# A change to a kernel

A Trainium2 kernel in Tile for eight cores. Each change is traced through the code before it is run; then its result is given, and at the end why.

## The inputs

From the reference program:

~~~python
kernel_name = 'mk_xattn_seq_d2_seqx_r2_cbe095'
~~~

The reference program's inputs, by name, type and shape, before any split over the cores:

~~~text
x: bfloat16 [4, 1024, 512]
ctx_1024: bfloat16 [4, 64, 512]
fside_Bx16xSxS2_0: bfloat16 [4, 16, 1024, 64]
L0_xattn_wq: bfloat16 [512, 1024]
L0_xattn_bq: bfloat16 [1024]
L0_xattn_wk: bfloat16 [512, 1024]
L0_xattn_bk: bfloat16 [1024]
L0_xattn_wv: bfloat16 [512, 1024]
L0_xattn_bv: bfloat16 [1024]
L0_xattn_wo: bfloat16 [1024, 512]
L0_xattn_bo: bfloat16 [512]
L0_xattn_ln_g: bfloat16 [512]
L0_xattn_ln_b: bfloat16 [512]
L1_xattn_ln1_g: bfloat16 [512]
L1_xattn_ln1_b: bfloat16 [512]
L1_xattn_ln2_g: bfloat16 [512]
L1_xattn_ln2_b: bfloat16 [512]
L1_xattn_ln3_g: bfloat16 [512]
L1_xattn_ln3_b: bfloat16 [512]
L1_xattn_a1_wq: bfloat16 [512, 512]
L1_xattn_a1_wk: bfloat16 [512, 512]
L1_xattn_a1_wv: bfloat16 [512, 512]
L1_xattn_a1_wo: bfloat16 [512, 512]
L1_xattn_a1_bo: bfloat16 [512]
L1_xattn_a2_wq: bfloat16 [512, 512]
L1_xattn_a2_wk: bfloat16 [512, 512]
L1_xattn_a2_wv: bfloat16 [512, 512]
L1_xattn_a2_wo: bfloat16 [512, 512]
L1_xattn_a2_bo: bfloat16 [512]
L1_xattn_ff_w1: bfloat16 [512, 4096]
L1_xattn_ff_b1: bfloat16 [4096]
L1_xattn_ff_w2: bfloat16 [2048, 512]
L1_xattn_ff_b2: bfloat16 [512]
L1_xattn_d_q1: bfloat16 [1]
L1_xattn_d_k1: bfloat16 [1]
L1_xattn_d_v1: bfloat16 [1]
L1_xattn_d_w1: bfloat16 [1]
L1_xattn_d_q2: bfloat16 [1]
L1_xattn_d_k2: bfloat16 [1]
L1_xattn_d_v2: bfloat16 [1]
L1_xattn_d_w2: bfloat16 [1]
~~~

## The kernel

This version passes the check below. Parts that the changes do not touch are left out, as marked.

~~~python
import ml_dtypes
import numpy as np
import concourse.bass as bass
import concourse.tile as tile
from concourse import mybir
from concourse.libnrt import (
    TRN2_NUM_CORES_PER_NODE,
    PhysicalAddress,
    get_dma_mask_from_physical,
    logical_to_physical_core_id,
)
A = mybir.ActivationFunctionType
O = mybir.AluOpType
D = mybir.dt
X = mybir.AxisListType.X
BF = D.bfloat16
F16 = D.float16
F32 = D.float32
I16 = D.int16
NODE = TRN2_NUM_CORES_PER_NODE
SCALE = 32 ** -0.5
SAFE = 80.0
QK_MAX = 32 * 128 * 128
IDENT, IDENT2, NEG, HOT, INDK, IND16 = 0, 128, 256, 384, 448, 450
NCON = 1474
def input_shard_spec():
    bt = ("core_a", "core_b")
    return {
        "x": (bt, "hbm", None),
        "ctx_1024": (bt, None, None),
        "fside_Bx16xSxS2_0": (bt, None, "hbm", None),
    }
def _phys(logical, odd):
    return logical_to_physical_core_id(logical, odd, trn_type="TRN2")
# ... lines 35 to 47 left out
def kernel(tc: tile.TileContext, ins: dict, outs: list) -> None:
    nc = tc.nc
    V, S, T, G = nc.vector, nc.scalar, nc.tensor, nc.gpsimd
    L0 = {k[9:]: v for k, v in ins.items() if k.startswith("L0_xattn_")}
    L1 = {k[9:]: v for k, v in ins.items() if k.startswith("L1_xattn_")}
    groups = [list(range(8))]
    ctab = nc.inline_tensor(_consts())
    ET = mybir.EngineType
    with (
# ... lines 57 to 59 left out
        tc.tile_pool(name="dr", bufs=4, space=bass.MemoryType.DRAM) as dr,
# ... lines 61 to 63 left out
    ):
        turn = [0]
        def mtile(shape, dt=F32, bank=None):
            if bank is None:
                bank = turn[0]
                turn[0] ^= 1
            return psM.tile(shape, dt, tag=f"m{bank}", name=f"m{bank}")
        def atile(shape, dt=F32):
            return psA.tile(shape, dt, tag="a", name="a")
        def stile(shape, dt=F32):
            return psS.tile(shape, dt, tag="s", name="s")
        l0p = tc.sbuf_pool(name="l0w", bufs=1)
        l0w = l0p.__enter__()
        def load(out, in_):
            nc.sync.dma_start(out=out, in_=in_)
        def load_w(pool, ap, kt, n, name):
            t = big[name] if name in big else pool.tile([128, kt, n], BF, name=name)
            load(t[:], ap[:, :].rearrange("(k p) n -> p k n", p=128))
            return t
        vrow0 = cst.tile([24, 128], BF, name="vrow0")
        vrow1 = cst.tile([56, 128], BF, name="vrow1")
        def load_vec(dst, r0, ap, n):
            load(dst[r0:r0 + n, :], ap[:].rearrange("(r e) -> r e", e=128))
        big = {}
        for nm, shp in (("wq0", [128, 4, 1024]), ("wk0", [128, 4, 1024]), ("bias", [128, 16, 4, 64]),
                        ("wv0", [128, 4, 1024]), ("wo0", [128, 8, 512]), ("q0", [128, 8, 512]), ("xT", [128, 4, 512])):
            big[nm] = l0w.tile(shp, BF, name=nm)
        x_sb = l0w.tile([128, 4, 512], BF, name="x_sb")
        con = cst.tile([128, NCON], BF, name="con")
        ctx_sb = l0w.tile([64, 512], BF, name="ctx_sb")
        load(con[:, 0:450], ctab[:, 0:450])
        load(x_sb[:], ins["x"][0].rearrange("(p t) d -> p t d", t=4))
        load_vec(vrow0, 0, L0["bq"], 8)
        load_vec(vrow0, 8, L0["bk"], 8)
        load_vec(vrow0, 16, L0["bv"], 8)
        load(ctx_sb[:], ins["ctx_1024"][0])
        wq0 = load_w(l0w, L0["wq"], 4, 1024, "wq0")
        wk0 = load_w(l0w, L0["wk"], 4, 1024, "wk0")
        bias = big["bias"]
        fs = ins["fside_Bx16xSxS2_0"][0].rearrange("h (p t) k -> p h t k", t=4)
        for hh in range(2):
            load(bias[:, 8 * hh:8 * hh + 8], fs[:, 8 * hh:8 * hh + 8])
        load(con[:, 450:], ctab[:, 450:])
        dlr = cst.tile([1, 8], BF, name="dlr")
        dkeys = ["d_q1", "d_k1", "d_v1", "d_w1", "d_q2", "d_k2", "d_v2", "d_w2"]
        def load_d(i):
            load(dlr[0:1, i:i + 1], L1[dkeys[i]][:].unsqueeze(0))
        rows = cst.tile([128, 512], BF, name="rows")
        ones = cst.tile([128, 128], BF, name="ones")
        V.memset(ones[:], 1.0)
        brow = [(ones[32 * i:32 * i + 1, :], rows[32 * i:32 * i + 1, :]) for i in range(4)]
        def load_row(i, ap):
            load(rows[32 * i:32 * i + 1, :], ap[:].unsqueeze(0))
        wv0 = load_w(l0w, L0["wv"], 4, 1024, "wv0")
        load_row(0, L0["bo"])
        load_d(0)
        wo0 = load_w(l0w, L0["wo"], 8, 512, "wo0")
        gb0 = l0w.tile([128, 2, 512], BF, name="gb0")
        load(gb0[:, 0, :], L0["ln_g"][:].partition_broadcast(128))
        load(gb0[:, 1, :], L0["ln_b"][:].partition_broadcast(128))
        load_d(1)
        w1k = load_w(l0w, L1["a1_wk"], 4, 512, "w1k")
        load_vec(vrow1, 0, L1["ln1_g"], 4)
        load_vec(vrow1, 4, L1["ln1_b"], 4)
        load_d(2)
        load_d(3)
        w1v = load_w(l0w, L1["a1_wv"], 4, 512, "w1v")
        load_vec(vrow1, 8, L1["ln2_g"], 4)
        load_vec(vrow1, 12, L1["ln2_b"], 4)
        load_d(4)
        load_d(5)
        w1q = load_w(l0w, L1["a1_wq"], 4, 512, "w1q")
        load_vec(vrow1, 16, L1["ln3_g"], 4)
        load_vec(vrow1, 20, L1["ln3_b"], 4)
        load_d(6)
        load_d(7)
        w2k = load_w(l0w, L1["a2_wk"], 4, 512, "w2k")
        load_vec(vrow1, 24, L1["ff_b1"], 32)
        load_row(1, L1["a1_bo"])
        load_row(2, L1["a2_bo"])
        load_row(3, L1["ff_b2"])
        w2v = load_w(l0w, L1["a2_wv"], 4, 512, "w2v")
        w2o = load_w(l0w, L1["a2_wo"], 4, 512, "w2o")
        w2q = load_w(act, L1["a2_wq"], 4, 512, "w2q")
        w1o = load_w(act, L1["a1_wo"], 4, 512, "w1o")
        ident = con[:, IDENT:IDENT + 128]
        ident2 = con[:, IDENT2:IDENT2 + 128]
        negid = con[:, NEG:NEG + 128]
        indk = con[:, INDK:INDK + 2]
        ind16 = con[0:16, IND16:IND16 + 1024]
        def rstd_of(mv, eps):
            t = wk.tile([128, 8], F32, name="lnt", bufs=6)
            v, w, a = t[:, 0:1], t[:, 1:2], t[:, 3:4]
            ti = wk.tile([128, 2], D.int32, name="lni", bufs=6)
# ... lines 158 to 168 left out
        def rstd_n(var, eps, n):
            t = wk.tile([128, 5, n], F32, name="lnt2", bufs=4)
            ti = wk.tile([128, 2, n], D.int32, name="lni2", bufs=4)
# ... lines 172 to 184 left out
        def ln_stats(src, eps):
            st = wk.tile([128, 6], F32, name="st", bufs=6)
            V.bn_stats(st[:], src)
            mv = wk.tile([128, 2], F32, name="mv", bufs=6)
            V.bn_aggr(mv[:], st[:])
            return mv[:, 0:1], rstd_of(mv, eps)
        def transpose_aff(dst, src, nt, gcol, bcol, on_act=False, mt=None):
            p = (mt or mtile)([128, 4, nt, 128], BF)
            for d in range(4):
                for i in range(nt):
                    T.transpose(p[:, d, i, :], src[:, i, 128 * d:128 * d + 128], ident)
            for d in range(4):
                o, i_ = dst[:, d, 0:128 * nt], p[:, d].rearrange("p i q -> p (i q)")
                g, b = vec1[:, gcol + d:gcol + d + 1], vec1[:, bcol + d:bcol + d + 1]
                if on_act and d % 2:
                    S.activation(o, i_, A.Identity, bias=b, scale=g)
                else:
                    V.tensor_scalar(o, i_, g, b, op0=O.mult, op1=O.add)
        def quant(dst, src, i, on_act):
            shp = list(src.shape)
            n = int(np.prod(shp[1:]))
            q = wk.tile([shp[0], n], I16, name="q16", tag="q16", bufs=3)
            qv = q[:] if len(shp) == 2 else q[:].rearrange("p (a b) -> p a b", a=shp[1])
            if on_act:
                S.activation(qv, src, A.Identity, scale=inv[0:shp[0], i:i + 1])
            else:
                V.tensor_scalar(qv, src, inv[0:shp[0], i:i + 1], None, op0=O.mult)
            V.tensor_scalar(dst, qv, 127.0, -128.0, op0=O.min, op1=O.max)
        def bias_row(p, i, **kw):
            T.matmul(p, brow[i][0], brow[i][1], **kw)
        xT = big["xT"]
        n1 = l0w.tile([128, 4, 512], BF, name="n1")
        V.memset(n1[:, 0, :], 0.0)
        p = stile([128, 512])
        for i in range(8):
            T.matmul(p[:], n1[:, 0, 0:128], n1[:, 0, :], start=True, stop=True)
        for t in range(4):
            p = mtile([128, 4, 128], BF)
# ... lines 223 to 227 left out
        vec0 = cst.tile([128, 24], F32, name="vec0")
        V.tensor_copy(vec0[:], pv[:])
        bk8 = cst.tile([128, 8], F32, name="bk8")
        V.tensor_scalar(bk8[:], vec0[:, 8:16], 0.125, None, op0=O.mult)
        ctxT = cst.tile([128, 4, 64], BF, name="ctxT")
# ... lines 233 to 236 left out
        kbd = l0w.tile([128, 8, 128], BF, name="kbd")
        vbd = l0w.tile([128, 8, 128], BF, name="vbd")
        k2bd = act.tile([128, 4, 256], BF, name="k2bd")
        v2bd = l0w.tile([128, 4, 128], BF, name="v2bd")
        Oslow = act.tile([128, 4, 512], BF, name="Oslow")
# ... lines 242 to 244 left out
        def l0_q(c):
            p = atile([128, 512])
            for k in range(4):
                T.matmul(p[:], wq0[:, k, 128 * c:128 * c + 128], xT[:, k, :], start=k == 0, stop=k == 3)
            S.activation(q0[:, c, :], p[:], A.Identity, bias=vec0[:, c:c + 1])
        def ctx_proj(w, nch, p):
            for c in range(nch):
                for k in range(4):
                    T.matmul(p[:, c, :], w[:, k, 128 * c:128 * c + 128], ctxT[:, k, :], start=k == 0, stop=k == 3)
            return p
# ... lines 255 to 263 left out
        VW0 = l0w.tile([128, 8, 512], BF, name="VW0")
        def l0_values():
            p = ctx_proj(wv0, 8, mtile([128, 8, 64], bank=0))
            for j in range(2):
                sl = slice(64 * j, 64 * j + 64)
                V.tensor_tensor(vbd[sl, :, sl], p[sl, :, :], vec0[sl, 16:24].unsqueeze(2).to_broadcast([64, 8, 64]),
                                op=O.add)
            for c in range(8):
                p = atile([128, 512])
                T.matmul(p[:], vbd[:, c, :], wo0[:, c, :], start=True, stop=True)
                S.copy(VW0[:, c, :], p[:])
        vec1 = cst.tile([128, 56], F32, name="vec1")
        dl = cst.tile([128, 8], F32, name="dl")
        inv = cst.tile([128, 9], F32, name="inv")
        der = cst.tile([128, 7], F32, name="der")
        unsafe = cst.tile([1, 2], D.int32, name="unsafe")
        hot = cst.tile([128, 64], BF, name="hot")
        def scalars():
            pv = mtile([128, 56], BF, bank=1)
            T.transpose(pv[:], vrow1[:], ident[0:56, 0:56])
            V.tensor_copy(vec1[:], pv[:])
            pd = mtile([128, 8], bank=1)
            T.matmul(pd[:], ones[0:1, :], dlr[:], start=True, stop=True)
            V.tensor_copy(dl[:], pd[:])
            V.reciprocal(inv[:, 0:8], dl[:])
            for i in range(2):
                V.scalar_tensor_tensor(der[:, 2 * i:2 * i + 1], dl[:, 4 * i:4 * i + 1], SCALE,
                                       dl[:, 4 * i + 1:4 * i + 2], op0=O.mult, op1=O.mult)
                V.tensor_tensor(der[:, 2 * i + 1:2 * i + 2], dl[:, 4 * i + 2:4 * i + 3],
                                dl[:, 4 * i + 3:4 * i + 4], op=O.mult)
            V.tensor_scalar(der[:, 4:5], der[:, 1:2], float(2 ** 24), None, op0=O.mult)
            flg = cst.tile([128, 5], F32, name="flg")
            V.tensor_scalar(flg[:, 2:3], dl[:, 3:4], 1 / 255.4, None, op0=O.is_ge)
            for i in range(2):
                V.tensor_tensor(flg[:, 0:1], der[:, 2 * i:2 * i + 1], der[:, 2 * i:2 * i + 1], op=O.mult)
                V.tensor_scalar(flg[:, 3 + i:4 + i], flg[:, 0:1], (SAFE / QK_MAX) ** 2, None, op0=O.is_le)
            V.tensor_tensor(flg[:, 3:4], flg[:, 3:4], flg[:, 2:3], op=O.mult)
            V.tensor_scalar(unsafe[:], flg[0:1, 3:5], -1.0, 1.0, op0=O.mult, op1=O.add)
            V.tensor_tensor(der[:, 6:7], der[:, 2:3], flg[:, 4:5], op=O.mult)
            V.tensor_tensor(der[:, 5:6], der[:, 0:1], flg[:, 3:4], op=O.mult)
            V.tensor_scalar(inv[:, 8:9], dl[:, 3:4], -1.0, flg[:, 3:4], op0=O.add, op1=O.mult)
            V.tensor_scalar(inv[:, 8:9], inv[:, 8:9], 1.0, None, op0=O.add)
            V.tensor_scalar(hot[:], con[:, HOT:HOT + 64], inv[:, 8:9], None, op0=O.mult)
        x1 = act.tile([128, 4, 512], BF, name="x1")
        kvo = [act.tile([128, 2, 1024], BF, name=f"kvo{i}") for i in range(2)]
        kvp = [act.tile([128, 2, 1024], BF, name=f"kvp{i}") for i in range(2)]
        Qbd = [act.tile([128, 4, 4, 256], BF, name=f"Qbd{i}") for i in range(2)]
        for z in Qbd:
            G.memset(z[:], 0.0)
        st0 = [{} for _ in range(4)]
        def l0_scores(t):
            s = stile([128, 16, 64])
            sf = s[:].rearrange("p h k -> p (h k)")
            for n in range(2):
                T.matmul(sf[:, 512 * n:512 * n + 512], ident2, bias[:, 8 * n:8 * n + 8, t, :], start=True, stop=False)
                for c in range(4 * n, 4 * n + 4):
                    T.matmul(sf[:, 128 * c:128 * c + 128], q0[:, c, 128 * t:128 * t + 128], kbd[:, c, :],
                             start=False, stop=c == 4 * n + 3)
            mx = wk.tile([128, 16], BF, name="mx")
            V.tensor_reduce(mx[:], s[:], axis=X, op=O.max)
            st0[t].update(s=s, sf=sf, mx=mx)
        def l0_softmax(t):
            s, sf, mx = st0[t]["s"], st0[t]["sf"], st0[t]["mx"]
            pm = mtile([16, 128], bank=1)
            T.matmul(pm[:], mx[:], negid, start=True, stop=True)
            nm = wk.tile([16, 128], BF, name="nm")
            S.copy(nm[:], pm[:])
            for n in range(2):
                T.matmul(sf[:, 512 * n:512 * n + 512], nm[:], ind16[:, 512 * n:512 * n + 512], start=False, stop=True,
                         skip_group_check=True)
            e = l0w.tile([128, 16, 64], BF, name="e0", bufs=2)
            S.activation(e[:], s[:], A.Exp)
            sm = wk.tile([128, 16], F32, name="sm")
            V.tensor_reduce(sm[:], e[:], axis=X, op=O.add)
            rs = wk.tile([128, 16], F32, name="rs")
            V.reciprocal(rs[:], sm[:])
            pn = l0w.tile([128, 16, 64], BF, name="pn", bufs=2)
            G.tensor_tensor(pn[:], e[:], rs[:].unsqueeze(2).to_broadcast([128, 16, 64]), op=O.mult)
            st0[t]["pn"] = pn
        def l0_out(t):
            pnf = st0[t]["pn"][:].rearrange("p h k -> p (h k)")
            pt = mtile([128, 8, 128], BF, bank=0)
            for c in range(8):
                T.transpose(pt[:, c, :], pnf[:, 128 * c:128 * c + 128], ident)
            PT = l0w.tile([128, 8, 128], BF, name="PT", bufs=2)
            S.copy(PT[:], pt[:])
            p = atile([128, 512])
            T.matmul(p[:], ident, x_sb[:, t, :], start=True, stop=False)
            bias_row(p[:], 0, start=False, stop=False)
            for c in range(8):
                T.matmul(p[:], PT[:, c, :], VW0[:, c, :], start=False, stop=c == 7)
            st0[t]["p"] = p
        def l0_norm(hf):
            ts_ = (2 * hf, 2 * hf + 1)
            mv = wk.tile([128, 2, 2], F32, name="mvn", bufs=4)
            us = []
            for i, t in enumerate(ts_):
                p = st0[t]["p"]
                st = wk.tile([128, 6], F32, name="st", bufs=6)
                V.bn_stats(st[:], p[:])
                V.bn_aggr(mv[:, :, i], st[:])
                u = l0w.tile([128, 512], F32, name="u", bufs=2)
                V.scalar_tensor_tensor(u[:], p[:], mv[:, 0, i:i + 1], gb0[:, 0, :], op0=O.subtract, op1=O.mult)
                us.append(u)
            r = rstd_n(mv[:, 1, :], 1e-6, 2)
            mv = wk.tile([128, 2, 2], F32, name="mvn", bufs=4)
            for i, t in enumerate(ts_):
                V.scalar_tensor_tensor(x1[:, t, :], us[i][:], r[:, i:i + 1], gb0[:, 1, :], op0=O.mult, op1=O.add)
                st = wk.tile([128, 6], F32, name="st", bufs=6)
                V.bn_stats(st[:], x1[:, t, :])
                V.bn_aggr(mv[:, :, i], st[:])
            r = rstd_n(mv[:, 1, :], 1e-5, 2)
            for i, t in enumerate(ts_):
                V.tensor_scalar(n1[:, t, :], x1[:, t, :], mv[:, 0, i:i + 1], r[:, i:i + 1], op0=O.subtract, op1=O.mult)
        def proj_q(w, src, dst, i, wd, on_act, mt=None):
            n = 512 // wd
            for gp in range(4 // n):
                p = (mt or mtile)([128, n, wd])
                for gi in range(n):
                    g = n * gp + gi
                    for k in range(4):
                        T.matmul(p[:, gi, :], w[:, k, 128 * g:128 * g + 128], src[:, k, 0:wd], start=k == 0, stop=k == 3)
                quant(dst(gp), p[:].rearrange("p a b -> p (a b)"), i, on_act)
        def quant_big(dst, src, i):
            for h in range(2):
                sl = slice(512 * h, 512 * h + 512)
                quant(dst[:, sl], src[:, sl], i, True)
        def qkv_half(hf):
            hT = l0w.tile([128, 4, 256], BF, name="hT", bufs=2)
            transpose_aff(hT, n1[:, 2 * hf:2 * hf + 2, :], 2, 0, 4, True, mt=lambda *a: mtile(*a, bank=1))
            kv = kvo[hf]
            p = stile([128, 4, 256])
            for g in range(4):
                for k in range(4):
                    T.matmul(p[:, g, :], w1k[:, k, 128 * g:128 * g + 128], hT[:, k, :], start=k == 0, stop=k == 3)
            quant_big(kv[:, 0, :], p[:].rearrange("p a b -> p (a b)"), 1)
            p = stile([128, 2, 512])
            for i in range(2):
                for k in range(4):
                    T.matmul(p[:, i, :], hT[:, k, 128 * i:128 * i + 128], w1v[:, k, :], start=k == 0, stop=k == 3)
            quant_big(kv[:, 1, :].bitcast(F16), p[:].rearrange("p a b -> p (a b)"), 2)
            with tc.collective(replica_groups=groups, shared_outs=[kvp[hf][:]], sems=1,
                               alternate_barrier_sems=True) as cc:
                for arm in tc.SwitchCoreId([ET.Pool], n=4 * NODE):
                    odd = arm.node_id_4 & 1
                    me, peer = _phys(arm.logical, odd), _phys(arm.logical ^ 1, odd)
                    pa = PhysicalAddress.from_phys(peer)
                    mask = get_dma_mask_from_physical(me, peer)
                    assert mask == 0xFFFF
                    cc.remote_dma(kvp[hf][:].rearrange("p a b -> p (a b)"), kv[:].rearrange("p a b -> p (a b)"),
                                  remote_sem=cc.sems[0], pid=pa.pnc, routing_id=pa.rid, dma_engine_mask=mask)
                cc.wait_inc(cc.sems[0], 16, acquire=[kvp[hf][:]])
            st0[hf]["hT"] = hT
        def q_half(hf):
            p = stile([128, 4, 256])
            for g in range(4):
                for k in range(4):
                    T.matmul(p[:, g, :], w1q[:, k, 128 * g:128 * g + 128], st0[hf]["hT"][:, k, :],
                             start=k == 0, stop=k == 3)
            for gp in range(2):
                q = wk.tile([128, 2, 256], I16, name="q16", tag="q16", bufs=3)
                S.activation(q[:], p[:, 2 * gp:2 * gp + 2, :], A.Identity, scale=inv[:, 0:1])
                for j in range(4):
                    sl = slice(32 * j, 32 * j + 32)
                    V.tensor_scalar(Qbd[hf][sl, 2 * gp:2 * gp + 2, j, :], q[sl, :, :], 127.0, -128.0, op0=O.min, op1=O.max)
        VW2 = act.tile([128, 8, 512], BF, name="VW2")
        def cross_kv():
            k2 = l0w.tile([128, 4, 64], BF, name="k2")
            quant(k2[:], ctx_proj(w2k, 4, mtile([128, 4, 64]))[:], 5, True)
            v2 = l0w.tile([128, 4, 64], BF, name="v2")
            quant(v2[:], ctx_proj(w2v, 4, mtile([128, 4, 64]))[:], 6, True)
            for rb in range(4):
                sl = slice(32 * rb, 32 * rb + 32)
                G.tensor_copy(k2bd[sl, :, 64 * rb:64 * rb + 64], k2[sl, :, :])
                G.tensor_copy(v2bd[sl, :, 64 * (rb % 2):64 * (rb % 2) + 64], v2[sl, :, :])
            for g in range(4):
                for i in range(2):
                    p = atile([128, 512])
                    sl = slice(64 * i, 64 * i + 64)
                    T.matmul(p[:], v2bd[sl, g, :], w2o[sl, g, :], start=True, stop=True)
                    V.tensor_scalar(VW2[:, 2 * g + i, :], p[:], der[:, 3:4], None, op0=O.mult)
        l0_scores(0)
        l0_scores(1)
        l0_softmax(0)
        l0_values()
        l0_softmax(1)
        l0_scores(2)
        l0_out(0)
        l0_softmax(2)
        l0_scores(3)
        l0_out(1)
        l0_softmax(3)
        l0_norm(0)
        l0_out(2)
        scalars()
        l0_out(3)
        qkv_half(0)
        l0_norm(1)
        q_half(0)
        qkv_half(1)
        q_half(1)
        cross_kv()
        l0p.__exit__(None, None, None)
        ffp = tc.sbuf_pool(name="ffw", bufs=1, reuse_waits="tile")
        ffw = ffp.__enter__()
        pieces = [(0,), (1,), (2,), (3,)]
        w1 = ffw.tile([128, 4, 4096], BF, name="w1")
        w2 = ffw.tile([128, 16, 512], BF, name="w2")
        OTs = [ffw.tile([128, 4, 128 * len(tl)], BF, name=f"OT{i}") for i, tl in enumerate(pieces)]
        w1v_ = L1["ff_w1"][:, :].rearrange("(k p) n -> p k n", p=128)
        w2v_ = L1["ff_w2"][:, :].rearrange("(k p) n -> p k n", p=128)
        ffloads = []
        for c in (2048, 2560, 3072, 3584, 0, 512, 1024, 1536):
# ... lines 477 to 479 left out
        for f in ffloads:
            load(*f)
        kvs = [kvo[0], kvo[1], kvp[0], kvp[1]]
        rv, rv2 = [nc.values_load(unsafe[:, i:i + 1], engines=[ET.PE, ET.Activation, ET.DVE], min_val=0, max_val=1,
                                  skip_runtime_bounds_check_because="1 - a product of comparison results is 0 or 1")
                   for i in range(2)]
        def self_attn_true_max():
            for t in range(4):
                hf, c0 = t // 2, 128 * (t % 2)
                for g in range(4):
                    o = atile([128, 128])
                    for j in range(4):
                        sl = slice(32 * j, 32 * j + 32)
                        s = stile([128, 1024])
                        for cp in range(4):
                            T.matmul(s[:, 256 * cp:256 * cp + 256], Qbd[hf][sl, g, j, c0:c0 + 128],
                                     kvs[cp][sl, 0, 256 * g:256 * g + 256], start=True, stop=True)
                        m = wk.tile([128, 4], F32, name="smx")
                        V.tensor_reduce(m[:, 0:1], s[:], axis=X, op=O.max)
                        V.tensor_scalar(m[:, 1:2], m[:, 0:1], der[:, 0:1], -1.0, op0=O.mult, op1=O.mult)
                        e = ffw.tile([128, 1024], BF, name="se", tag="E", bufs=6)
                        S.activation(e[:], s[:], A.Exp, scale=der[:, 0:1], bias=m[:, 1:2], accum_out=m[:, 2:3])
                        V.reciprocal(m[:, 3:4], m[:, 2:3])
                        V.tensor_tensor(m[:, 3:4], m[:, 3:4], inv[:, 3:4], op=O.mult)
                        q = ffw.tile([128, 1024], I16, name="sq", tag="E", bufs=6)
                        V.tensor_scalar(q[:], e[:], m[:, 3:4], 255.0, op0=O.mult, op1=O.min)
                        P = ffw.tile([128, 1024], BF, name="sp", tag="E", bufs=6)
                        V.tensor_scalar(P[:], q[:], 0.0, None, op0=O.max)
                        pt = mtile([128, 8, 128], BF)
                        for c in range(8):
                            T.transpose(pt[:, c, :], P[:, 128 * c:128 * c + 128], ident)
                        PT = ffw.tile([128, 8, 128], F16, name="spt", tag="E", bufs=6)
                        V.tensor_copy(PT[:], pt[:])
                        for c in range(8):
                            v0 = 512 * (c % 2) + 32 * (4 * g + j)
                            T.matmul(o[sl, :], kvs[c // 2][:, 1, v0:v0 + 32].bitcast(F16), PT[:, c, :],
                                     start=c == 0, stop=c == 7)
                    V.tensor_scalar(Oslow[:, g, 128 * t:128 * t + 128], o[:], der[:, 1:2], None, op0=O.mult)
        with tc.If(rv > 0):
            self_attn_true_max()
        class Unit:
            def __init__(u, pi, g):
                u.pi, u.g, u.t = pi, g, pieces[pi][0]
                u.fast = pi == 3 and g > 1
            def scores(u, i):
                if i == 0:
                    u.E = ffw.tile([128, 8, 4, 128], BF, name="E", tag="E", bufs=6)
                s = stile([128, 2, 4, 128])
                q0_ = 128 * (u.t % 2)
                for ci in range(2):
                    k0 = 256 * u.g + 128 * ci
                    T.matmul(s[:, ci].rearrange("p j q -> p (j q)"), kvs[i][:, 0, k0:k0 + 128],
                             Qbd[u.t // 2][:, u.g, :, q0_:q0_ + 128], start=True, stop=True)
                S.activation(u.E[:, 2 * i:2 * i + 2], s[:], A.Exp, scale=der[:, 5:6])
            def sums(u, i):
                if i == 0:
                    u.su = atile([128, 64])
                for c in (2 * i, 2 * i + 1):
                    for b in range(2):
                        for j in range(4):
                            T.matmul(u.su[32 * j:32 * j + 32, :], hot[:, 32 * b:32 * b + 32],
                                     u.E[:, c, j, 64 * b:64 * b + 64], start=c == 0 and b == 0, stop=c == 7 and b == 1)
            def recips(u):
                u.rb = wk.tile([128, 64], BF, name="rb", bufs=3)
                with nc.allow_low_precision(reason="the weights are rounded to integers next"):
                    V.reciprocal(u.rb[:], u.su[:])
                u.R = ffw.tile([128, 4, 128], BF, name="R", tag="R", bufs=4)
                if not u.fast:
                    rd = dr.tile([128, 64], BF, name="rd")
                    load(rd[:], u.rb[:])
                    load(u.R[:], rd[:].rearrange("(j d) q -> j (d q)", d=32)[:, 0:128].partition_broadcast(128))
            def spread(u):
                p = mtile([128, 4, 128])
                for b in range(2):
                    for j in range(4):
                        r = IDENT + 32 * j + b
                        T.matmul(p[:, j, 64 * b:64 * b + 64], con[:, r:r + 1].to_broadcast([128, 128]), u.rb[:],
                                 start=True, stop=True)
                S.copy(u.R[:], p[:])
            def weights(u):
                for cp in (3, 0, 1, 2):
                    e = u.E[:, 2 * cp:2 * cp + 2]
                    on_pool = cp == 3 and not u.fast
                    (G if on_pool else V).tensor_tensor(e.bitcast(I16), e, u.R[:].unsqueeze(1)
                                                        .to_broadcast([128, 2, 4, 128]), op=O.mult)
# ... lines 565 to 579 left out
        def finish(ps, xout, nout):
            nt = len(ps)
            mv = wk.tile([128, 2, nt], F32, name="mvn", bufs=4)
            for i in range(nt):
                S.copy(xout[:, i, :], ps[i][:])
                st = wk.tile([128, 6], F32, name="st", bufs=6)
                V.bn_stats(st[:], ps[i][:])
                V.bn_aggr(mv[:, :, i], st[:])
            r = rstd_n(mv[:, 1, :], 1e-5, nt)
            for i in range(nt):
                V.tensor_scalar(nout[:, i, :], xout[:, i, :], mv[:, 0, i:i + 1], r[:, i:i + 1],
                                op0=O.subtract, op1=O.mult)
        res = {}
        gat = []
        def front(pi):
# ... lines 595 to 598 left out
            x2 = act.tile([128, nt, 512], BF, name="xh", tag="xh", bufs=8)
            n2 = act.tile([128, nt, 512], BF, name="nh", tag="nh", bufs=4)
# ... lines 601 to 612 left out
            h2 = ffw.tile([128, 4, w], BF, name="h2", tag="h2", bufs=2)
            transpose_aff(h2, n2, nt, 8, 12, last, mt=mt)
            yield 3
            Q2 = ffw.tile([128, 4, w], BF, name="Q2", tag="Q2", bufs=2)
# ... lines 617 to 619 left out
            E = ffw.tile([128, 8, w], BF, name="E2", tag="U", bufs=2)
            def scores(scale, nm=None):
                for cp in range(8 // n):
                    s = mt([128, n, w])
                    for i in range(n):
                        c = n * cp + i
                        T.matmul(s[:, i, :], k2bd[:, c // 2, 128 * (c % 2):128 * (c % 2) + 128], Q2[:, c // 2, :],
                                 start=True, stop=nm is None)
                        if nm is not None:
                            T.matmul(s[:, i, :], ind16[:, 128 * c:128 * c + 128], nm, start=False, stop=True)
                    S.activation(E[:, n * cp:n * cp + n, :], s[:], A.Exp, scale=scale)
            scores(der[:, 6:7])
            with tc.If(rv2 > 0):
                mx = wk.tile([128, nt, 16], BF, name="mx2", bufs=2)
# ... lines 634 to 645 left out
                nm = wk.tile([16, w], BF, name="nm2", bufs=2)
# ... lines 647 to 653 left out
            rc = wk.tile([128, 16 * nt], F32, name="rc2", bufs=2)
            V.reciprocal(rc[:], su[:].rearrange("p a b -> p (a b)"))
            rb = wk.tile([128, 16 * nt], BF, name="rb2", bufs=2)
# ... lines 657 to 661 left out
            r16 = wk.tile([16, w], BF, name="r16", bufs=2)
# ... lines 663 to 673 left out
            x3 = act.tile([128, nt, 512], BF, name="xh", tag="xh", bufs=8)
            n3 = act.tile([128, nt, 512], BF, name="nh", tag="nh", bufs=4)
# ... lines 676 to 687 left out
            h3 = ffw.tile([128, 4, w], BF, name="h3", tag="h3", bufs=4)
# ... lines 689 to 691 left out
        def ffn(pi, U):
# ... lines 693 to 697 left out
            def ff1(c0, off):
                p = stile([128, n, w])
                for i in range(n):
                    col = off + 128 * (c0 + i)
                    for k in range(4):
                        T.matmul(p[:, i, :], w1[:, k, col:col + 128], h3[:, k, :], start=k == 0, stop=k == 3)
                return p
# ... lines 705 to 724 left out
            for i in range(nt):
# ... lines 726 to 730 left out
                y = ffw.tile([128, 512], BF, name="y", bufs=2)
# ... lines 732 to 734 left out
                cc.wait_inc(cc.sems[t], inc, acquire=[gat[t][:]])
                load(outv[:, :, t, :], gat[t][:])
                yield
        units = [Unit(pi, g) for pi in range(4) for g in range(4)]
        todo = {}
        gens = []
        def at(k, f):
            todo.setdefault(k, []).append(f)
        for n_, u in enumerate(units):
            k = 4 * n_ + 4
            for i in range(4):
                at(k - 2 + i, lambda u=u, i=i: u.sums(i))
            at(k + 1, u.recips)
            kv_ = k + 11
            if u.fast:
                at(k + 2, u.spread)
                kv_ = k + (9 if u.g == 2 else 7)
            if u.g == 3:
                at(kv_ + 3, lambda u=u: gens.append([front(u.pi), 0]))
            at(kv_ - 3, u.weights)
            at(kv_, lambda u=u: u.values(0, 4))
            at(kv_ + 1, lambda u=u: u.values(4, 8))
        def pump(k=10 ** 9):
            for e in list(gens):
                if k >= e[1]:
                    try:
                        e[1] = k + (next(e[0]) or 1)
                    except StopIteration:
                        gens.remove(e)
        def drain():
            while gens:
                for e in gens:
                    e[1] = 0
                pump()
        with tc.manual_schedule(engines={ET.SP, ET.PE}):
            for k in range(64):
                units[k // 4].scores(k % 4)
                for f in todo.get(k, []):
                    f()
                pump(k)
# ... lines 775 to 778 left out
        Us = [ffw.tile([128, 2, 16, 128], BF, name="U", tag="E", bufs=6) for _ in range(2)]
        gat += [ffw.tile([128, 8, 512], BF, name="ga", tag="E", bufs=6) for _ in range(4)]
        with tc.collective(replica_groups=groups, shared_outs=[g[:] for g in gat], sems=4) as cc:
            for pi in range(4):
                gens.append([ffn(pi, Us[pi // 2][:, pi % 2]), 0])
                drain()
        ffp.__exit__(None, None, None)
~~~

## The check

Each version is built for the chip and then run in the instruction-level simulator with its race detector on. The run must end, and the outputs must be finite and agree with the reference within bounds. A version can fail by a data race, a semaphore race, a deadlock, NaN or inf, wrong values, a read of memory that it has not written, or a refusal by the build. The simulator fills memory that was never written with NaN and refuses most reads of bytes that still belong to an earlier tile. Tile gives a tile its slot at its first write; tiles of one tag take their slots in the order in which the code first writes them, while other ready work may be reordered; a deadlock over slots is found when the kernel is built. The race detector takes semaphore waits and drains, with what follows from them, as order. Queue order serves between TensorE's matmuls and transposes, except in the row-tile case below; on another engine it does not order a compute instruction's write after an earlier compute instruction's read, whatever the distance. It also counts as data races, when nothing orders them, two engines on one PSUM bank and 32-partition quadrant, reads included; two matmuls from different row tiles of one tiling mode into one bank and quadrant; and two Pool instructions in which different Q7 cores both read or both write the same 16 partitions, the cores being counted from each operand's start partition. A wait on an engine's compute instruction covers its earlier compute instructions. Most reads of SBUF or PSUM bytes last written under another tensor's name are refused, padding included.

## Change 1, to the kernel above

~~~diff
--- before.py
+++ after.py
@@ -98,16 +98,19 @@
         load_vec(vrow0, 16, L0["bv"], 8)
         load(ctx_sb[:], ins["ctx_1024"][0])
         wq0 = load_w(l0w, L0["wq"], 4, 1024, "wq0")
+        dlr = cst.tile([1, 8], BF, name="dlr")
+        dkeys = ["d_q1", "d_k1", "d_v1", "d_w1", "d_q2", "d_k2", "d_v2", "d_w2"]
+        def load_d(i):
+            load(dlr[0:1, i:i + 1], L1[dkeys[i]][:].unsqueeze(0))
         wk0 = load_w(l0w, L0["wk"], 4, 1024, "wk0")
+        load_d(0)
         bias = big["bias"]
         fs = ins["fside_Bx16xSxS2_0"][0].rearrange("h (p t) k -> p h t k", t=4)
         for hh in range(2):
             load(bias[:, 8 * hh:8 * hh + 8], fs[:, 8 * hh:8 * hh + 8])
+            load_d(1 + hh)
         load(con[:, 450:], ctab[:, 450:])
-        dlr = cst.tile([1, 8], BF, name="dlr")
-        dkeys = ["d_q1", "d_k1", "d_v1", "d_w1", "d_q2", "d_k2", "d_v2", "d_w2"]
-        def load_d(i):
-            load(dlr[0:1, i:i + 1], L1[dkeys[i]][:].unsqueeze(0))
+        load_d(3)
         rows = cst.tile([128, 512], BF, name="rows")
         ones = cst.tile([128, 128], BF, name="ones")
         V.memset(ones[:], 1.0)
@@ -116,27 +119,23 @@
             load(rows[32 * i:32 * i + 1, :], ap[:].unsqueeze(0))
         wv0 = load_w(l0w, L0["wv"], 4, 1024, "wv0")
         load_row(0, L0["bo"])
-        load_d(0)
+        load_d(4)
         wo0 = load_w(l0w, L0["wo"], 8, 512, "wo0")
+        load_d(5)
         gb0 = l0w.tile([128, 2, 512], BF, name="gb0")
         load(gb0[:, 0, :], L0["ln_g"][:].partition_broadcast(128))
         load(gb0[:, 1, :], L0["ln_b"][:].partition_broadcast(128))
-        load_d(1)
+        load_d(6)
+        load_d(7)
         w1k = load_w(l0w, L1["a1_wk"], 4, 512, "w1k")
         load_vec(vrow1, 0, L1["ln1_g"], 4)
         load_vec(vrow1, 4, L1["ln1_b"], 4)
-        load_d(2)
-        load_d(3)
         w1v = load_w(l0w, L1["a1_wv"], 4, 512, "w1v")
         load_vec(vrow1, 8, L1["ln2_g"], 4)
         load_vec(vrow1, 12, L1["ln2_b"], 4)
-        load_d(4)
-        load_d(5)
         w1q = load_w(l0w, L1["a1_wq"], 4, 512, "w1q")
         load_vec(vrow1, 16, L1["ln3_g"], 4)
         load_vec(vrow1, 20, L1["ln3_b"], 4)
-        load_d(6)
-        load_d(7)
         w2k = load_w(l0w, L1["a2_wk"], 4, 512, "w2k")
         load_vec(vrow1, 24, L1["ff_b1"], 32)
         load_row(1, L1["a1_bo"])
@@ -200,10 +199,10 @@
                     S.activation(o, i_, A.Identity, bias=b, scale=g)
                 else:
                     V.tensor_scalar(o, i_, g, b, op0=O.mult, op1=O.add)
-        def quant(dst, src, i, on_act):
+        def quant(dst, src, i, on_act, tag="q16"):
             shp = list(src.shape)
             n = int(np.prod(shp[1:]))
-            q = wk.tile([shp[0], n], I16, name="q16", tag="q16", bufs=3)
+            q = wk.tile([shp[0], n], I16, name="q16", tag=tag, bufs=3)
             qv = q[:] if len(shp) == 2 else q[:].rearrange("p (a b) -> p a b", a=shp[1])
             if on_act:
                 S.activation(qv, src, A.Identity, scale=inv[0:shp[0], i:i + 1])
@@ -278,32 +277,33 @@
         der = cst.tile([128, 7], F32, name="der")
         unsafe = cst.tile([1, 2], D.int32, name="unsafe")
         hot = cst.tile([128, 64], BF, name="hot")
-        def scalars():
+        def vectors():
             pv = mtile([128, 56], BF, bank=1)
             T.transpose(pv[:], vrow1[:], ident[0:56, 0:56])
             V.tensor_copy(vec1[:], pv[:])
+        def scalars():
             pd = mtile([128, 8], bank=1)
             T.matmul(pd[:], ones[0:1, :], dlr[:], start=True, stop=True)
             V.tensor_copy(dl[:], pd[:])
             V.reciprocal(inv[:, 0:8], dl[:])
             for i in range(2):
-                V.scalar_tensor_tensor(der[:, 2 * i:2 * i + 1], dl[:, 4 * i:4 * i + 1], SCALE,
-                                       dl[:, 4 * i + 1:4 * i + 2], op0=O.mult, op1=O.mult)
-                V.tensor_tensor(der[:, 2 * i + 1:2 * i + 2], dl[:, 4 * i + 2:4 * i + 3],
+                G.tensor_tensor(der[:, 2 * i:2 * i + 1], dl[:, 4 * i:4 * i + 1], dl[:, 4 * i + 1:4 * i + 2], op=O.mult)
+                G.tensor_scalar(der[:, 2 * i:2 * i + 1], der[:, 2 * i:2 * i + 1], SCALE, None, op0=O.mult)
+                G.tensor_tensor(der[:, 2 * i + 1:2 * i + 2], dl[:, 4 * i + 2:4 * i + 3],
                                 dl[:, 4 * i + 3:4 * i + 4], op=O.mult)
-            V.tensor_scalar(der[:, 4:5], der[:, 1:2], float(2 ** 24), None, op0=O.mult)
+            G.tensor_scalar(der[:, 4:5], der[:, 1:2], float(2 ** 24), None, op0=O.mult)
             flg = cst.tile([128, 5], F32, name="flg")
-            V.tensor_scalar(flg[:, 2:3], dl[:, 3:4], 1 / 255.4, None, op0=O.is_ge)
+            G.tensor_scalar(flg[:, 2:3], dl[:, 3:4], 1 / 255.4, None, op0=O.is_ge)
             for i in range(2):
-                V.tensor_tensor(flg[:, 0:1], der[:, 2 * i:2 * i + 1], der[:, 2 * i:2 * i + 1], op=O.mult)
-                V.tensor_scalar(flg[:, 3 + i:4 + i], flg[:, 0:1], (SAFE / QK_MAX) ** 2, None, op0=O.is_le)
-            V.tensor_tensor(flg[:, 3:4], flg[:, 3:4], flg[:, 2:3], op=O.mult)
+                G.tensor_tensor(flg[:, 0:1], der[:, 2 * i:2 * i + 1], der[:, 2 * i:2 * i + 1], op=O.mult)
+                G.tensor_scalar(flg[:, 3 + i:4 + i], flg[:, 0:1], (SAFE / QK_MAX) ** 2, None, op0=O.is_le)
+            G.tensor_tensor(flg[:, 3:4], flg[:, 3:4], flg[:, 2:3], op=O.mult)
             V.tensor_scalar(unsafe[:], flg[0:1, 3:5], -1.0, 1.0, op0=O.mult, op1=O.add)
-            V.tensor_tensor(der[:, 6:7], der[:, 2:3], flg[:, 4:5], op=O.mult)
-            V.tensor_tensor(der[:, 5:6], der[:, 0:1], flg[:, 3:4], op=O.mult)
-            V.tensor_scalar(inv[:, 8:9], dl[:, 3:4], -1.0, flg[:, 3:4], op0=O.add, op1=O.mult)
-            V.tensor_scalar(inv[:, 8:9], inv[:, 8:9], 1.0, None, op0=O.add)
-            V.tensor_scalar(hot[:], con[:, HOT:HOT + 64], inv[:, 8:9], None, op0=O.mult)
+            G.tensor_tensor(der[:, 6:7], der[:, 2:3], flg[:, 4:5], op=O.mult)
+            G.tensor_tensor(der[:, 5:6], der[:, 0:1], flg[:, 3:4], op=O.mult)
+            G.tensor_scalar(inv[:, 8:9], dl[:, 3:4], -1.0, flg[:, 3:4], op0=O.add, op1=O.mult)
+            G.tensor_scalar(inv[:, 8:9], inv[:, 8:9], 1.0, None, op0=O.add)
+            G.tensor_scalar(hot[:], con[:, HOT:HOT + 64], inv[:, 8:9], None, op0=O.mult)
         x1 = act.tile([128, 4, 512], BF, name="x1")
         kvo = [act.tile([128, 2, 1024], BF, name=f"kvo{i}") for i in range(2)]
         kvp = [act.tile([128, 2, 1024], BF, name=f"kvp{i}") for i in range(2)]
@@ -331,8 +331,11 @@
             for n in range(2):
                 T.matmul(sf[:, 512 * n:512 * n + 512], nm[:], ind16[:, 512 * n:512 * n + 512], start=False, stop=True,
                          skip_group_check=True)
-            e = l0w.tile([128, 16, 64], BF, name="e0", bufs=2)
+            e = l0w.tile([128, 16, 64], BF, name="e0", bufs=3)
             S.activation(e[:], s[:], A.Exp)
+            st0[t]["e"] = e
+        def l0_sum(t):
+            e = st0[t]["e"]
             sm = wk.tile([128, 16], F32, name="sm")
             V.tensor_reduce(sm[:], e[:], axis=X, op=O.add)
             rs = wk.tile([128, 16], F32, name="rs")
@@ -384,24 +387,22 @@
                     for k in range(4):
                         T.matmul(p[:, gi, :], w[:, k, 128 * g:128 * g + 128], src[:, k, 0:wd], start=k == 0, stop=k == 3)
                 quant(dst(gp), p[:].rearrange("p a b -> p (a b)"), i, on_act)
-        def quant_big(dst, src, i):
-            for h in range(2):
-                sl = slice(512 * h, 512 * h + 512)
-                quant(dst[:, sl], src[:, sl], i, True)
         def qkv_half(hf):
             hT = l0w.tile([128, 4, 256], BF, name="hT", bufs=2)
             transpose_aff(hT, n1[:, 2 * hf:2 * hf + 2, :], 2, 0, 4, True, mt=lambda *a: mtile(*a, bank=1))
             kv = kvo[hf]
-            p = stile([128, 4, 256])
-            for g in range(4):
+            for gp in range(2):
+                p = mtile([128, 2, 256], bank=gp)
+                for gi in range(2):
+                    g = 2 * gp + gi
+                    for k in range(4):
+                        T.matmul(p[:, gi, :], w1k[:, k, 128 * g:128 * g + 128], hT[:, k, :], start=k == 0, stop=k == 3)
+                quant(kv[:, 0, 512 * gp:512 * gp + 512], p[:].rearrange("p a b -> p (a b)"), 1, True)
+            for i in range(2):
+                p = atile([128, 512])
                 for k in range(4):
-                    T.matmul(p[:, g, :], w1k[:, k, 128 * g:128 * g + 128], hT[:, k, :], start=k == 0, stop=k == 3)
-            quant_big(kv[:, 0, :], p[:].rearrange("p a b -> p (a b)"), 1)
-            p = stile([128, 2, 512])
-            for i in range(2):
-                for k in range(4):
-                    T.matmul(p[:, i, :], hT[:, k, 128 * i:128 * i + 128], w1v[:, k, :], start=k == 0, stop=k == 3)
-            quant_big(kv[:, 1, :].bitcast(F16), p[:].rearrange("p a b -> p (a b)"), 2)
+                    T.matmul(p[:], hT[:, k, 128 * i:128 * i + 128], w1v[:, k, :], start=k == 0, stop=k == 3)
+                quant(kv[:, 1, 512 * i:512 * i + 512].bitcast(F16), p[:], 2, True)
             with tc.collective(replica_groups=groups, shared_outs=[kvp[hf][:]], sems=1,
                                alternate_barrier_sems=True) as cc:
                 for arm in tc.SwitchCoreId([ET.Pool], n=4 * NODE):
@@ -415,23 +416,24 @@
                 cc.wait_inc(cc.sems[0], 16, acquire=[kvp[hf][:]])
             st0[hf]["hT"] = hT
         def q_half(hf):
-            p = stile([128, 4, 256])
-            for g in range(4):
-                for k in range(4):
-                    T.matmul(p[:, g, :], w1q[:, k, 128 * g:128 * g + 128], st0[hf]["hT"][:, k, :],
-                             start=k == 0, stop=k == 3)
             for gp in range(2):
+                p = mtile([128, 2, 256], bank=gp)
+                for gi in range(2):
+                    g = 2 * gp + gi
+                    for k in range(4):
+                        T.matmul(p[:, gi, :], w1q[:, k, 128 * g:128 * g + 128], st0[hf]["hT"][:, k, :],
+                                 start=k == 0, stop=k == 3)
                 q = wk.tile([128, 2, 256], I16, name="q16", tag="q16", bufs=3)
-                S.activation(q[:], p[:, 2 * gp:2 * gp + 2, :], A.Identity, scale=inv[:, 0:1])
+                S.activation(q[:], p[:], A.Identity, scale=inv[:, 0:1])
                 for j in range(4):
                     sl = slice(32 * j, 32 * j + 32)
                     V.tensor_scalar(Qbd[hf][sl, 2 * gp:2 * gp + 2, j, :], q[sl, :, :], 127.0, -128.0, op0=O.min, op1=O.max)
         VW2 = act.tile([128, 8, 512], BF, name="VW2")
         def cross_kv():
             k2 = l0w.tile([128, 4, 64], BF, name="k2")
-            quant(k2[:], ctx_proj(w2k, 4, mtile([128, 4, 64]))[:], 5, True)
+            quant(k2[:], ctx_proj(w2k, 4, mtile([128, 4, 64]))[:], 5, True, tag="q16s")
             v2 = l0w.tile([128, 4, 64], BF, name="v2")
-            quant(v2[:], ctx_proj(w2v, 4, mtile([128, 4, 64]))[:], 6, True)
+            quant(v2[:], ctx_proj(w2v, 4, mtile([128, 4, 64]))[:], 6, True, tag="q16s")
             for rb in range(4):
                 sl = slice(32 * rb, 32 * rb + 32)
                 G.tensor_copy(k2bd[sl, :, 64 * rb:64 * rb + 64], k2[sl, :, :])
@@ -445,17 +447,22 @@
         l0_scores(0)
         l0_scores(1)
         l0_softmax(0)
+        l0_softmax(1)
+        l0_sum(0)
+        l0_scores(2)
+        l0_softmax(2)
         l0_values()
-        l0_softmax(1)
-        l0_scores(2)
+        l0_sum(1)
+        l0_scores(3)
+        l0_softmax(3)
         l0_out(0)
-        l0_softmax(2)
-        l0_scores(3)
+        l0_sum(2)
         l0_out(1)
-        l0_softmax(3)
+        l0_sum(3)
         l0_norm(0)
         l0_out(2)
         scalars()
+        vectors()
         l0_out(3)
         qkv_half(0)
         l0_norm(1)
@@ -467,6 +474,7 @@
         ffp = tc.sbuf_pool(name="ffw", bufs=1, reuse_waits="tile")
         ffw = ffp.__enter__()
         pieces = [(0,), (1,), (2,), (3,)]
+        E0 = ffw.tile([128, 8, 4, 128], BF, name="E", tag="E", bufs=6)
         w1 = ffw.tile([128, 4, 4096], BF, name="w1")
         w2 = ffw.tile([128, 16, 512], BF, name="w2")
         OTs = [ffw.tile([128, 4, 128 * len(tl)], BF, name=f"OT{i}") for i, tl in enumerate(pieces)]
@@ -501,10 +509,10 @@
                         S.activation(e[:], s[:], A.Exp, scale=der[:, 0:1], bias=m[:, 1:2], accum_out=m[:, 2:3])
                         V.reciprocal(m[:, 3:4], m[:, 2:3])
                         V.tensor_tensor(m[:, 3:4], m[:, 3:4], inv[:, 3:4], op=O.mult)
-                        q = ffw.tile([128, 1024], I16, name="sq", tag="E", bufs=6)
-                        V.tensor_scalar(q[:], e[:], m[:, 3:4], 255.0, op0=O.mult, op1=O.min)
-                        P = ffw.tile([128, 1024], BF, name="sp", tag="E", bufs=6)
-                        V.tensor_scalar(P[:], q[:], 0.0, None, op0=O.max)
+                        q = e[:].bitcast(I16)
+                        V.tensor_scalar(q, e[:], m[:, 3:4], 255.0, op0=O.mult, op1=O.min)
+                        P = e
+                        V.tensor_scalar(P[:], q, 0.0, None, op0=O.max)
                         pt = mtile([128, 8, 128], BF)
                         for c in range(8):
                             T.transpose(pt[:, c, :], P[:, 128 * c:128 * c + 128], ident)
@@ -515,15 +523,16 @@
                             T.matmul(o[sl, :], kvs[c // 2][:, 1, v0:v0 + 32].bitcast(F16), PT[:, c, :],
                                      start=c == 0, stop=c == 7)
                     V.tensor_scalar(Oslow[:, g, 128 * t:128 * t + 128], o[:], der[:, 1:2], None, op0=O.mult)
-        with tc.If(rv > 0):
-            self_attn_true_max()
+        def guard():
+            with tc.If(rv > 0):
+                self_attn_true_max()
         class Unit:
             def __init__(u, pi, g):
                 u.pi, u.g, u.t = pi, g, pieces[pi][0]
                 u.fast = pi == 3 and g > 1
             def scores(u, i):
                 if i == 0:
-                    u.E = ffw.tile([128, 8, 4, 128], BF, name="E", tag="E", bufs=6)
+                    u.E = E0 if u is units[0] else ffw.tile([128, 8, 4, 128], BF, name="E", tag="E", bufs=6)
                 s = stile([128, 2, 4, 128])
                 q0_ = 128 * (u.t % 2)
                 for ci in range(2):
@@ -740,12 +749,21 @@
         gens = []
         def at(k, f):
             todo.setdefault(k, []).append(f)
+        order = [(units[g], i) for i in (0, 2, 1, 3) for g in range(4)]
+        order += [(u, i) for u in units[4:] for i in range(4)]
+        at(13, guard)
         for n_, u in enumerate(units):
             k = 4 * n_ + 4
-            for i in range(4):
-                at(k - 2 + i, lambda u=u, i=i: u.sums(i))
+            if u.pi == 0:
+                k = 13 + u.g
+                for i in range(4):
+                    at(k + 1, lambda u=u, i=i: u.sums(i))
+                kv_ = 23 + 2 * u.g
+            else:
+                for i in range(4):
+                    at(k - 2 + i, lambda u=u, i=i: u.sums(i))
+                kv_ = k + 11
             at(k + 1, u.recips)
-            kv_ = k + 11
             if u.fast:
                 at(k + 2, u.spread)
                 kv_ = k + (9 if u.g == 2 else 7)
@@ -768,7 +786,8 @@
                 pump()
         with tc.manual_schedule(engines={ET.SP, ET.PE}):
             for k in range(64):
-                units[k // 4].scores(k % 4)
+                u, i = order[k]
+                u.scores(i)
                 for f in todo.get(k, []):
                     f()
                 pump(k)
~~~

### Trace

1. Hunks in order.
- `dlr`, `dkeys`, `load_d` move up; the eight one-element loads are spread earlier.
- `quant` gains `tag`; `cross_kv` uses tag `q16s` (3 buffers in `wk`).
- `scalars` splits into `vectors` and `scalars`; most [128,1] ops move from DVE to Pool.
- `l0_softmax` splits off `l0_sum`; `e0` goes from 2 to 3 buffers.
- `qkv_half` and `q_half` leave `stile` for `mtile` banks 0/1 and `atile`.
- The layer-0 calls are reordered.
- `E0` is made first in `ffw`, tag `E`.
- `self_attn_true_max` works in place in `e`; the `If` becomes `guard()`, called at k=13.
- Piece 0 scores run in the order i = 0, 2, 1, 3 over four units; its sums, weights and values get new times.

2. Does every byte of `dlr` still get written? Indices: 0; then 1 and 2 from `1 + hh`; then 3, 4, 5, 6, 7. All eight precede `T.matmul(pd[:], ones[0:1, :], dlr[:]...)`. `load_d` is defined before its first call, and `vrow1` still has its loads before `vectors()`, whose `vec1` is first needed in `qkv_half(0)`.

3. Are the Pool operands legal? `dl`, `der`, `flg`, `inv`, `con` and `hot` are all SBUF; the PSUM copy `V.tensor_copy(dl[:], pd[:])` stays on DVE. `flg[0:1, 3:5]` is read by DVE after Pool wrote it, a dependency between named tiles that Tile turns into a semaphore. Every new Pool op starts at partition 0 with 128 rows, so each Q7 core meets only its own 16 partitions. The Trainium skill's GPSIMD page warns about a core reading what another core wrote; these starts avoid that. `(d0*d1)*SCALE` against `(d0*SCALE)*d1` differs by fp32 rounding only. `inv[:, 8:9]` is still (d-1)*flag+1.

4. Softmax slots. `e` tiles: t=0, 1, 2 take three slots; t=3 reuses that of t=0, read by `l0_sum(0)` earlier. `pn`: sum(0), sum(1) take two; sum(2) follows `l0_out(0)`, sum(3) follows `l0_out(1)`. Score PSUM: scores(2) follows softmax(0) and (1); scores(3) follows softmax(2). No wait points backwards.

5. PSUM in `qkv_half`. `p = mtile([128, 2, 256], bank=gp)` is 2*256*4 = 2048 B, one bank. The gi=1 start clears bits of a bank in which gi=0 has finished; data stays, as the PSUM page states. `atile([128, 512])` is also 2048 B. Slices 0:512 and 512:1024 cover both halves of `kv`.

6. Can the new `atile` in `qkv_half(0)` deadlock? `l0_out(2)` and `l0_out(3)` leave two `a` tiles live, and their readers are in `l0_norm(1)`, coded after `qkv_half(0)`. With two `a` buffers (the pool line is left out), the value matmul waits for those reads. The reads are `bn_stats(st[:], p[:])` and the `scalar_tensor_tensor` into `u`. They need `st` (6 buffers, four used), `u` (2 buffers, freed by the `x1` writes of norm(0)), `mvn` (4 buffers, two used) and `gb0`. None comes from `qkv_half(0)`, and `l0_norm` has no PE instruction. This part is outside `manual_schedule`, so ready DVE work can go ahead. No cycle in the dataflow; it does lean on that reordering past the coded collective.

7. Space. `l0w` in bytes: six 8192 blocks 49152, xT 4096, x_sb 4096, ctx_sb 1024, gb0 2048, six weights 24576, n1 4096, kbd+vbd+v2bd 5120, VW0 8192, e0 6144, pn 4096, PT 4096, u 4096, hT 4096, k2+v2 1024: 125952. `act`: 71680. `cst`: about 5984. Visible `wk` with explicit buffers, `q16s` 1536 included: about 7552, plus 448 per default buffer. With two of those the total is 212064 against about 208 KiB. It fits narrowly. Undisclosed `wk` tiles are not counted; `mv`, `lnt` and `lni` (576 B) are counted though no printed line calls `ln_stats`. `ffw` printed is 120832, below `l0w`.

8. `E0` placement: same shape, tag and buffer count as the other units, and `E0 if u is units[0]` is evaluated after `units` exists. Its first writer is `units[0].scores(0)` at k=0. It stays first in tag order.

9. Guard slots. At k=13 units 0 to 3 hold four `E` slots. Each trip needs `se` and `spt`: 4+2 = 6. The next `se` reuses the last `se`, whose final reader is the transposes; the next `spt` follows the PV matmuls. Six suffice, because `sq` and `sp` are gone. `q = e[:].bitcast(I16)` maps each 2-byte element onto itself under one name, so nothing is read after being replaced. The engines used are PE, ACT and DVE, those of `values_load`. No `su` exists yet; the first is at k=14. `Oslow` is written at 13, before the first `values` at 23.

10. Piece 0 order. Unit 0: chunks at k=0, 4, 8, 12; sums at 14. Unit 3: last chunk at k=15; sums at 17. i=0 comes first for each unit, so `u.E` exists. In the todo list sums precede `recips`, and all four sums run i=0..3, so start and stop flags are in order.

11. `E` slots later. Units 4 and 5 start at k=16 and 20: six live. Unit 6 starts at k=24, coded before unit 0's `values(4, 8)`, also at 24. Is that a cycle? The PE scores write only `stile`; the `E` slot is needed by `S.activation`, which is not under manual order. PE goes on to unit 0's values (first in that todo list), freeing its slot. At k=28 unit 1 (values at 26) has freed one; at 32 unit 2 (28); at 36 unit 3 (30); at 40 unit 4 (32). This closes.

12. `R` has 4 buffers: recips at 14, 15, 16, 17 fill them; unit 4 at 21 follows unit 0's weights at 20; unit 5 at 25 follows those at 22. For `a`: at k=25 `su` of unit 5 is open. If `values` (left out) also uses `a`, unit 1's takes the one unit 0 ended at 24. Front(0) starts at 32, after unit 3's values at 30; `front` itself is mostly left out.

13. Weighing: the riskiest accesses are the `atile` in `qkv_half(0)`, closed by the independent reads in `l0_norm(1)`, and unit 6's `E`, closed by unit 0's `values(4, 8)` needing nothing from it. The narrow space total is the next risk. No printed line gives a certain fault, so the forecast is that the version passes.

Verdict before the run: it passes the check (chance of passing: 74 in 100).

### Result

The version deadlocked.

~~~text
concourse.bass_interp.DeadlockException: Deadlock detected!
Tile se_2097 (needed by I-2087, BassTileConditionalBlock from kernel.py::527) is waiting for a slot of tag 'E' of pool 'ffw' (bufs=6); only 4 of that tag's slots are held (by E_1997, E_2032, E_2037, E_2042), but this control-flow block can't start until as many are free as its body uses.
If the tiles on a line above must be live at the same time, raise bufs= for their tag or give some of them another tag.
Core 0, ins I-4233, InstMatmult from kernel.py::540 deadlocked waiting for instruction I-2087, BassTileConditionalBlock from kernel.py::527 to start in instruction I-4233
Core 0, ins I-4233, InstMatmult from kernel.py::540 deadlocked waiting for instruction I-4199, InstMatmult from kernel.py::503 to start in instruction I-4233
Core 0, ins I-4234, InstMatmult from kernel.py::540 deadlocked waiting for instruction I-4233, InstMatmult from kernel.py::540 to start in instruction I-4234
Core 0, ins I-4234, InstMatmult from kernel.py::540 deadlocked waiting for instruction I-4199, InstMatmult from kernel.py::503 to start in instruction I-4234
Core 0, ins I-4235, InstActivation from kernel.py::542 deadlocked waiting for instruction I-4233, InstMatmult from kernel.py::540 to complete in instruction I-4235
Core 0, ins I-4235, InstActivation from kernel.py::542 deadlocked waiting for instruction I-4234, InstMatmult from kernel.py::540 to complete in instruction I-4235
Core 0, ins I-4235, InstActivation from kernel.py::542 deadlocked waiting for instruction I-4199, InstMatmult from kernel.py::503 to start in instruction I-4235
Core 0, ins I-4237, InstMatmult from kernel.py::549 deadlocked waiting for instruction I-4124, InstMatmult from kernel.py::523 to start in instruction I-4237
Core 0, ins I-4237, InstMatmult from kernel.py::549 deadlocked waiting for instruction I-4234, InstMatmult from kernel.py::540 to start in instruction I-4237
[cut]
~~~

## Trying a fix

The message says that the conditional block with `se_2097` cannot start until as many slots of tag `E` are free as its body uses; four of six are held. At k=13, `order` has run i=0, 2, 1 of units 0 to 3 and i=3 of units 0 and 1, so `E0` and three more `E` tiles are live. Their readers, sums and values, are coded from k=14, and PE is in manual order: `InstMatmult` I-4233 waits for block I-2087. Two slots are free. The body makes a new `se` and `spt` in each of 64 trips, and the block can't start until as many slots are free as its whole body uses, so step 9's reuse argument does not hold. `at(13, guard)` set this off. A repair must cap the body at two slots: `e` and `PT` made once before the loops do so, keep the late guard and take no space.

~~~diff
--- before.py
+++ after.py
@@ -493,4 +493,6 @@
                    for i in range(2)]
         def self_attn_true_max():
+            e = ffw.tile([128, 1024], BF, name="se", tag="E", bufs=6)
+            PT = ffw.tile([128, 8, 128], F16, name="spt", tag="E", bufs=6)
             for t in range(4):
                 hf, c0 = t // 2, 128 * (t % 2)
@@ -506,5 +508,4 @@
                         V.tensor_reduce(m[:, 0:1], s[:], axis=X, op=O.max)
                         V.tensor_scalar(m[:, 1:2], m[:, 0:1], der[:, 0:1], -1.0, op0=O.mult, op1=O.mult)
-                        e = ffw.tile([128, 1024], BF, name="se", tag="E", bufs=6)
                         S.activation(e[:], s[:], A.Exp, scale=der[:, 0:1], bias=m[:, 1:2], accum_out=m[:, 2:3])
                         V.reciprocal(m[:, 3:4], m[:, 2:3])
@@ -517,5 +518,4 @@
                         for c in range(8):
                             T.transpose(pt[:, c, :], P[:, 128 * c:128 * c + 128], ident)
-                        PT = ffw.tile([128, 8, 128], F16, name="spt", tag="E", bufs=6)
                         V.tensor_copy(PT[:], pt[:])
                         for c in range(8):
~~~

The body now names two `E` tiles, 4+2 = 6, so the block can start; units 4 and 5 take the slots at k=16 and 20 after it ends. Each trip writes all of `e` and `PT` before reading them, and Tile orders a rewrite after earlier reads. No space is added. The fit is exact, and a fault in the left-out `values` or `front`, or in later slot timing, may have been hidden; that is the larger doubt. Chance of passing: 80 in 100.

The patched version was refused by the build.

~~~text
(TensorTensor: I-4453)Source Kernel "test_kernel:timed_kernel"File "kernel.py",line 572 [ERROR] [NCC_EBIR028] Integer TensorTensor operation mult requires matching dtypes for all operands, got in0=bfloat16 in1=bfloat16 out=int16 - All operands of an integer TensorTensor operation on Pool must have the same dtype. Shift operations are the exception where in1 (shift amount) must be uint32.
~~~

### A second try, on top of the first

The first fault is gone: the build no longer reports a deadlock and refuses one instruction instead, which the deadlock had hidden. `TensorTensor` I-4453 at line 572 is the multiply in `weights`. For cp == 3 of each unit that is not `fast`, `on_pool` picks `G`, with `e` and `u.R` in bfloat16 and `e.bitcast(I16)` as output; NCC_EBIR028 wants one dtype for all operands of an integer multiply on Pool. Neither the change nor the first try touched this line, and nothing printed explains why it passed in the kernel above. A repair has to take this form off Pool. VectorE already runs it for cp 0, 1 and 2, so cp == 3 can join them; a bfloat16 product on Pool followed by a cast would round twice. The other printed Pool `tensor_tensor` calls have float outputs.

~~~diff
--- before.py
+++ after.py
@@ -569,6 +569,5 @@
                 for cp in (3, 0, 1, 2):
                     e = u.E[:, 2 * cp:2 * cp + 2]
-                    on_pool = cp == 3 and not u.fast
-                    (G if on_pool else V).tensor_tensor(e.bitcast(I16), e, u.R[:].unsqueeze(1)
+                    V.tensor_tensor(e.bitcast(I16), e, u.R[:].unsqueeze(1)
                                                         .to_broadcast([128, 2, 4, 128]), op=O.mult)
             def values(u, c0, c1):
~~~

All four multiplies of a unit now take the VectorE form that cp 0, 1 and 2 and the fast units use, so the named refusal should end. Slots and bytes stay as they were, and Tile orders the new engine's accesses. The doubt is what comes after: left-out lines may hold another such Pool instruction, the message names only one, and neither the simulated values nor the race detector has yet been reported on for this version. Chance of passing: 77 in 100.

The patched version passed the check.

The run confirms that with both patches the version passes; it was not run on a chip. The patches cure the deadlock for the check and end the refusal. They give up overlap between trips, which now share `e` and `PT`, and the Pool share of `weights`. "A repair must cap the body at two slots" is too strong: the message also offers another tag. Why the Pool multiply passed in the kernel above remains open.

## Why change 1 failed

The deciding rule is the deadlock message's own: a control-flow block "can't start until as many are free as its body uses". That number is not printed; it exceeds the two then free. Before the change, `with tc.If(rv > 0):` stood ahead of every unit's `E`, so all six slots were free.

The second rule is that of the refusal: an integer `TensorTensor` on Pool needs one dtype for all its operands, shifts excepted. It does not separate this version from the kernel before the change, which passed with the same multiply.

On a chip. The build stops while the instructions are being ordered, so no program exists and nothing reaches a chip.

The trace in hindsight. Step 9 failed. It wrote "4+2 = 6. The next `se` reuses the last `se`" and "Six suffice". That counts the tiles live at one moment and assumes that the block takes slots one by one, as straight-line code does. The assumption was never tested against what a control-flow block claims before it starts.

The move from ahead of the unit loop to `at(13, guard)` put the block where four slots were held by tiles whose readers come after it. That was a reason to ask about its start condition.

Step 13 then left the guard's slots out of its list of risks, and its sentence "No printed line gives a certain fault" was false: the printed `at(13, guard)`, with four `E` tiles held, gives the deadlock. The patched version passed with the guard still at k=13 and two `E` tiles in its body. No step weighed the mixed dtypes of the Pool multiply in `weights`, a line that the change left alone.

To carry over. When an `If` or another control-flow block moves to a place where tiles of a tag used in its body are already held, count the slots free at its start against what the whole body claims, not against what one trip keeps live. Then check whether the holders are freed only by work behind the block.
